# A change to a kernel

A Trainium2 kernel in Tile. Each change is traced through the code before it is run; then its result is given, and at the end why.

## The inputs

From the reference program:

~~~python
kernel_name = 'mk_gnn_ffn_d1_gnn_r8_1ae234'
~~~

The reference program's inputs, by name, type and shape:

~~~text
x: float32 [6250, 512]
src: int32 [100000]
dst: int32 [100000]
edge_attr_8: float32 [100000, 8]
L0_gnn_Wq: float32 [512, 512]
L0_gnn_bq: float32 [512]
L0_gnn_Wk: float32 [512, 512]
L0_gnn_bk: float32 [512]
L0_gnn_Wv: float32 [512, 512]
L0_gnn_bv: float32 [512]
L0_gnn_Wo: float32 [512, 512]
L0_gnn_bo: float32 [512]
L0_ffn_Wa: float32 [3, 160, 160]
L0_ffn_ba: float32 [3, 160]
L0_ffn_Ws: float32 [3, 160, 160]
L0_ffn_bs: float32 [3, 160]
~~~

## The kernel

This version passes the check below. Parts that the changes do not touch are left out, as marked.

~~~python
import math
from contextlib import ExitStack
import concourse.bass as bass
import concourse.tile as tile
from concourse import mybir
from concourse.ap import dram_disjoint_views
from concourse._compat import with_exitstack
F32 = mybir.dt.float32
I32 = mybir.dt.int32
BF16 = mybir.dt.bfloat16
AF = mybir.ActivationFunctionType
OP = mybir.AluOpType
AX = mybir.AxisListType
ET = mybir.EngineType
PSUM = bass.MemoryType.PSUM
DRAM = bass.MemoryType.DRAM
P = 128
NEG = -1e30
FLOOR = -1e29
EPS = 1e-5
LOB = 17
OFF = 2048
LOM = (1 << LOB) - 1
ROW = 9
GB = 4
TK = 512
LA = 2
CAP = [34] + [25, 24, 23, 22, 21, 21, 20, 20, 20, 19, 19, 19] + [18] * 5 + [17] * 4 + [16] * 5 \
    + [15] * 5 + [14] * 4 + [13] * 4 + [12] * 3 + [11] * 3 + [10, 9, 8]
PART = 12
CG = 16
# ... lines 32 to 35 left out
):
    nc = tc.nc
    N, D = x.shape
    E = src.shape[0]
    H = edge_attr.shape[1]
    DK = D // H
    KC = D // P
    GE = Wa.shape[1]
    assert D == 512 and H == 8 and GE == 160
    NB = -(-N // P)
    NP = NB * P
    CE = -(-E // P)
    REM = E - (P - 1) * CE
    LO = 1024
    NK = P * LO
    assert 0 < REM <= CE and CE + NB <= LO and NB <= 64 and P * CE < LOM and NP + OFF < (1 << 14)
    assert len(CAP) == NB and N > (NB - 1) * P
    SCALE = 1.0 / math.sqrt(DK)
    PARTS = ((0, 112), (112, P - 1))
    LASTR = N - (NB - 1) * P
    const = ctx.enter_context(tc.tile_pool(name="const", bufs=1))
    dram = ctx.enter_context(tc.tile_pool(name="dram", bufs=1, space=DRAM))
    def ctile(shape, name, dt=F32, pool=const):
        return pool.tile(shape, dt, tag=name, name=name)
# ... lines 60 to 66 left out
    nc.vector.tensor_copy(part, part_i)
    ident = ctile([P, P], "ident")
    nc.vector.tensor_scalar(ident, iota, part, None, op0=OP.is_equal)
    eps = ctile([P, 1], "eps")
    nc.vector.memset(eps, EPS)
# ... lines 72 to 81 left out
    def on_all(a, start, n):
        return bass.AP(tensor=a.tensor, offset=a.offset + start, ap=[[0, P], [1, n]])
    def gather(dst_t, table, idx):
        nc.gpsimd.indirect_dma_start(
            out=dst_t, out_offset=None, in_=table,
            in_offset=bass.IndirectOffsetOnAxis(ap=idx, axis=0))
    ow = ctx.enter_context(tc.tile_pool(name="ow", bufs=1))
# ... lines 89 to 102 left out
    def zeros(shape, name):
        t = ctile(shape, name, pool=ow)
        nc.gpsimd.memset(t, 0.0)
        return t
    w0 = zeros([8, (NC4 + 1) * P], "w0")
    w2 = zeros([P, NC4 + 1, 2 * NC4], "w2")
    b0 = ctile([P, NC4 + 1], "b0", pool=ow)
    b1 = ctile([P, NC4 + 1], "b1", pool=ow)
    b2 = ctile([P, NC4, 2], "b2", pool=ow)
    w1mm = [ctile([P, P], f"w1mm{s}", pool=ow) for s in range(2)]
# ... lines 113 to 119 left out
    def sort_rows(a, o, l):
        pat = "p (h w l) -> p h w l"
        av, ov = a.rearrange(pat, w=2, l=l), o.rearrange(pat, w=2, l=l)
        nc.vector.tensor_tensor(ov[:, :, 0, :], av[:, :, 0, :], av[:, :, 1, :], op=OP.min)
        nc.vector.tensor_tensor(ov[:, :, 1, :], av[:, :, 0, :], av[:, :, 1, :], op=OP.max)
    def flip_rows(a, o, m):
        av, ov = a.rearrange("p (h m) -> p h m", m=m), o.rearrange("p (h m) -> p h m", m=m)
        h = m // 2
        nc.vector.tensor_tensor(ov[:, :, :h], av[:, :, :h], av[:, :, m - 1:h - 1:-1], op=OP.min)
        nc.vector.tensor_tensor(ov[:, :, h:], av[:, :, h:], av[:, :, h - 1::-1], op=OP.max)
    def sort_all(bufs, nh, nl, sgn, alt, psum, tick):
# ... lines 131 to 135 left out
        def steps(v, todo):
            nonlocal cur
            for i, (f, l) in enumerate(todo):
                f(v[cur], v[1 - cur], l)
                cur = 1 - cur
                tick(len(todo) - 1 - i)
        def falling(n):
            return [(sort_rows, 1 << j) for j in range(n - 1, -1, -1)]
        nlb = nl.bit_length() - 1
        steps(lv, [st_ for k in range(1, nlb + 1)
                   for st_ in [(flip_rows, 1 << k)] + falling(k - 1)])
        for d in range(1, nh.bit_length()):
            for j0 in range(0, nj, 4):
                j1 = min(j0 + 4, nj)
                pt = psum.tile([P, 4 * P], F32, tag="st", name="st")
                for j in range(j0, j1):
                    nc.tensor.transpose(pt[:, (j - j0) * nh:(j - j0 + 1) * nh],
                                        lv[cur][:, j * P:(j + 1) * P], ident[:nh, :nh])
                nc.vector.tensor_tensor(
                    hv[1 - cur][:, j0 * nh:j1 * nh].rearrange("p (j h) -> p j h", h=nh),
# ... lines 156 to 159 left out
            for j0 in range(0, nj, 4):
                j1 = min(j0 + 4, nj)
                pt = psum.tile([P, 4 * P], F32, tag="st", name="st")
                for j in range(j0, j1):
                    nc.tensor.transpose(pt[:nh, (j - j0) * P:(j - j0 + 1) * P],
                                        hv[cur][:, j * nh:(j + 1) * nh], ident)
                nc.vector.tensor_copy(lv[1 - cur][:, j0 * P:j1 * P], pt[:nh, :(j1 - j0) * P])
            cur = 1 - cur
            steps(lv, falling(nlb))
        return lv[cur]
    with tc.tile_pool(name="sort", bufs=1, side="right") as sp, \
            tc.tile_pool(name="node", bufs=1, side="right") as wp, \
            tc.tile_pool(name="node2", bufs=2, side="right") as np2, \
            tc.tile_pool(name="sps", bufs=2, space=PSUM) as sps, \
            tc.tile_pool(name="nps", bufs=2, space=PSUM) as nps, \
# ... lines 175 to 190 left out
        nc.vector.tensor_scalar(twice, part, float(P - 1), float(CE - REM), op0=OP.is_equal,
                                op1=OP.mult)
        nc.vector.tensor_scalar(num_i, num_i, twice, None, op0=OP.subtract)
        nc.vector.tensor_scalar(col_i, col_i, twice, float(NP + OFF), op0=OP.is_lt, op1=OP.mult)
        nc.vector.tensor_scalar(ki[:, CE:], src_i[:, CE:], float(OFF), None, op0=OP.add)
# ... lines 196 to 213 left out
        SG = 7
        NG = -(-NB // SG)
# ... lines 216 to 220 left out
        def nrows(b):
            return min(P, N - b * P)
        def load_x(b):
            xts[b] = np2.tile([P, D], F32, tag="xt", name="xt", bufs=3 * SG)
            nc.sync.dma_start(xts[b][:nrows(b)], x[b * P:b * P + nrows(b)])
# ... lines 226 to 232 left out
        def load_row(row):
            t = np2.tile([65, D], F32, tag="row", name="row", bufs=2)
            nc.gpsimd.memset(t, 0.0)
            for i in S3:
                nc.sync.dma_start(t[i:i + 1], row.rearrange("(o n) -> o n", o=1))
            return t
        def split(o, t, n):
            m = S3[2] + n
            nc.vector.memset(o, 0.0)
            h = np2.tile([66, D], BF16, tag="half", name="half", bufs=2)
            nc.vector.tensor_copy(h[:m], t)
            nc.vector.tensor_copy(o[0:n], h[0:n])
            nc.vector.tensor_tensor(t, t, h[:m], op=OP.subtract)
            h = np2.tile([66, D], BF16, tag="half", name="half", bufs=2)
            nc.vector.tensor_copy(h[:m], t)
            nc.vector.tensor_copy(o[32:32 + n], h[32:32 + n])
            nc.vector.tensor_tensor(t, t, h[:m], op=OP.subtract)
            nc.vector.tensor_copy(o[64:64 + n], t[64:64 + n])
        split(bk3, load_row(bk), 1)
        for b in range(SG, 2 * SG):
            load_x(b)
        def stats(b):
            r = nrows(b)
            jk = np2.tile([P, D], F32, tag="jk", name="jk", bufs=1)
            nc.scalar.activation(jk[:r], xts[b][:r], AF.Copy, scale=-1.0 / D,
                                 accum_out=mean[:r, b:b + 1])
            jk = np2.tile([P, D], F32, tag="jk", name="jk", bufs=1)
            nc.scalar.activation(jk[:r], xts[b][:r], AF.Square, bias=mean[:r, b:b + 1], scale=1.0,
                                 accum_out=rstd[:r, b:b + 1])
        def group_sd(g):
            g0, g1 = g * SG, min(g * SG + SG, NB)
            nc.scalar.activation(rstd[:, g0:g1], rstd[:, g0:g1], AF.Sqrt, bias=eps, scale=1.0 / D)
        def group_rstd(g):
            g0, g1 = g * SG, min(g * SG + SG, NB)
            nc.vector.reciprocal(rstd[:, g0:g1], rstd[:, g0:g1])
            nc.vector.tensor_tensor(shft[:, g0:g1], mean[:, g0:g1], rstd[:, g0:g1], op=OP.mult)
        def norm(b):
            r = nrows(b)
            xn = np2.tile([P, D], F32, tag="xn", name="xn", bufs=4)
            xt = xts.pop(b)
            nc.sync.dma_start(xx_d[b * P:b * P + r, :D], xt[:r])
            nc.scalar.activation(xn[:r], xt[:r], AF.Identity, bias=shft[:r, b:b + 1],
                                 scale=rstd[:r, b:b + 1])
            nc.sync.dma_start(xx_d[b * P:b * P + r, D:], xn[:r])
            return xn
        def turn(b, xn):
            r = nrows(b)
            pt = nps.tile([P, KC, P], F32, tag="tr", name="tr")
            for c in range(KC):
                nc.tensor.transpose(pt[:, c, :r], xn[:r, c * P:(c + 1) * P], ident[:r, :r])
            xnT = np2.tile([P, KC, P], F32, tag="xnT", name="xnT", bufs=3)
            nc.scalar.copy(xnT[:, :, :r], pt[:, :, :r])
            return xnT
        def node_work():
# ... lines 287 to 294 left out
            for b in range(NB):
# ... lines 296 to 299 left out
                kvt = np2.tile([P, 2 * D], F32, tag="kvt", name="kvt", bufs=6)
                for i, nm_ in enumerate("kv"):
                    pm = nps.tile([P, D], F32, tag="mm", name="pm", bufs=4)
# ... lines 303 to 307 left out
                    if i == 0:
                        nc.tensor.matmul(pm[:r], ones3[:, :r], bk3, start=False, stop=True)
                        yield
                    nc.scalar.copy(kvt[:r, i * D:(i + 1) * D], pm[:r])
                nc.sync.dma_start(kv_d[b * P:b * P + r], kvt[:r])
                del xnT[b]
                if b + 3 < NB:
                    xn[b + 3] = norm(b + 3)
                for _ in range(3 if seen < b + 2 * SG else 1):
                    if seen < NB:
                        stats(seen)
# ... lines 319 to 324 left out
                if b == 3:
                    group_rstd(1)
                elif (b + 6) % SG == 0 and 2 <= (b + 6) // SG < NG:
                    group_rstd((b + 6) // SG)
                yield
        CB = 196
        eg_cm = tc.tile_pool(name="edge", bufs=2, side="right")
# ... lines 332 to 335 left out
        def load_edges(c0):
            c1 = min(c0 + CB, CE)
            bt = eg.tile([P, CB, H], F32, tag="bt", name="bt")
            dt_ = eg.tile([P, CB], I32, tag="dt", name="dt")
# ... lines 340 to 346 left out
            if last:
# ... lines 348 to 350 left out
                nc.sync.dma_start(dt_[P - 1:, :last], dst[r0:r0 + last].rearrange(
                    "(p c) -> p c", p=1))
            return bt, dt_, c0, c1
        def load_step(s, w):
            wn = eg.tile([P, 2, GE], F32, tag="wn", name="wn")
            nc.sync.dma_start(wn[:, 0, :], w[1, :P, :])
            nc.sync.dma_start(wn[:R2, 1, :], w[1, P:, :])
            return wn
        rows = []
        def other_work():
# ... lines 361 to 365 left out
            yield
            chunks = list(range(0, CE, CB))
            cur = load_edges(chunks[0])
            for i in range(6):
                yield
            for i in range(len(chunks)):
                nxt = load_edges(chunks[i + 1]) if i + 1 < len(chunks) else None
                for _ in range(5):
                    yield
                bt, dt_, c0, c1 = cur
                R = eg.tile([P, CB, ROW], F32, tag="R", name="R")
# ... lines 377 to 393 left out
            for i in S3:
                nc.gpsimd.tensor_copy(bv3[:, :, i], bvc)
                nc.gpsimd.memset(one3[:, i + 1:i + 2], 1.0)
            wns = [load_step(s, w) for s, w in enumerate((Wa, Ws))]
            for s, (w, b_) in enumerate(((Wa, ba), (Ws, bs))):
                for p_ in range(2):
                    c = 2 * s + p_
                    cl = slice(c * R2, (c + 1) * R2)
                    with nc.allow_non_contiguous_dma(reason="a few columns of small matrices"):
# ... lines 403 to 410 left out
                        nc.sync.dma_start(w2[cl, NC4, 2 * c:2 * c + 2], wc[P:])
                        for l, bt in ((0, b0), (1, b1)):
                            bc = b_[l].rearrange("(p n) -> p n", n=1)
                            nc.sync.dma_start(bt[:, c:c + 1], bc[:P])
                            nc.sync.dma_start(bt[cl, NC4:], bc[P:])
                        nc.sync.dma_start(b2[:, c, :], on_all(b_, 2 * GE + 100, 2))
                    yield
            for _ in range(6):
                yield
            pb = nps.tile([P, D], F32, tag="tr", name="pb")
            for c in range(KC):
                nc.tensor.matmul(pb[:66], bv3[:, c, :], wo[:, c, :], start=(c == 0), stop=False)
            nc.tensor.matmul(pb[:66], one3, bor, start=False, stop=True)
            bot = ctile([66, D], "bot", pool=wp)
            nc.scalar.copy(bot, pb[:66])
            rows.extend([(bq3, bqt, 1), (bo3, bot, 2)])
            yield
            for s, wn in enumerate(wns):
                pt = [nps.tile([P, D], F32, tag="tr", name="ptw") for _ in range(2)]
                for ic, (i0, ni) in enumerate(((0, P), (P, R2))):
                    nc.tensor.transpose(pt[ic][:ni, :P], wn[:, 0, i0:i0 + ni], ident)
                    nc.tensor.transpose(pt[ic][:ni, P:GE], wn[:R2, 1, i0:i0 + ni], ident[:R2, :R2])
                nc.scalar.copy(w1mm[s], pt[0][:, :P])
                for p_ in range(2):
# ... lines 435 to 445 left out
        def work(units):
            count[1] += units
            while count[1] >= 1:
                count[1] -= 1
                next(nodes, None)
        def tick(left):
            count[0] += 1
            if count[0] > 12 and left > 1:
                work(2.2 if left < 11 else 1.7)
            if count[0] % 3 == 0:
                next(others, None)
# ... lines 457 to 461 left out
        gp = ctx2.enter_context(tc.tile_pool(name="gr", bufs=7, side="right"))
# ... lines 463 to 466 left out
        dg = ctile([P, P], "dg", pool=sp)
        nc.vector.tensor_scalar(dg, ident, F0, None, op0=OP.mult)
        ones = ctile([P, P], "ones", pool=sp)
        nc.gpsimd.memset(ones, 1.0)
        pF = sps.tile([P, 4 * P], F32, tag="st", name="pF")
        nc.tensor.matmul(pF[:, :P], ones, dg, start=True, stop=True)
        Fr = ctile([P, P], "Fr", pool=sp)
        nc.vector.tensor_copy(Fr, pF[:, :P])
# ... lines 475 to 481 left out
        for c0 in range(0, NB, SG):
            n = min(SG, NB - c0)
            cmp = gp.tile([P, SG, P], F32, tag="gr", name="cmp")
# ... lines 485 to 492 left out
        for b in range(NB):
            gr = gp.tile([P, LO], F32, tag="gr", name="gr")
# ... lines 495 to 501 left out
        pP = sps.tile([P, 4 * P], F32, tag="st", name="pP")
        nc.tensor.transpose(pP[:64, :P], Pn, ident)
        nc.tensor.transpose(pP[:NB, P:P + 1], Pn[0:1, 1:NB + 1], ident[0:1, 0:1])
        PT = ctile([64, P + 1], "PT", pool=sp)
        nc.vector.tensor_copy(PT[:, :P], pP[:64, :P])
        nc.vector.tensor_copy(PT[:NB, P:], pP[:NB, P:P + 1])
        dgT = ctile([64, P], "dgT", pool=sp)
        nc.vector.tensor_tensor(dgT[:NB], PT[:NB, 1:], PT[:NB, :P], op=OP.subtract)
        nc.vector.tensor_scalar(dgT[:NB], dgT[:NB], -1.0, None, op0=OP.add)
        dgT_i = ctile([64, P], "dgT_i", I32, pool=sp)
# ... lines 512 to 519 left out
        pT = sps.tile([P, 4 * P], F32, tag="st", name="pT")
        nc.tensor.transpose(pT[:, :64], srt2, ident[:64, :64])
        pk_i = ctile([P, 64], "pk_i", I32, pool=sp)
        nc.vector.tensor_copy(pk_i, pT[:, :64])
# ... lines 524 to 541 left out
    with nc.allow_non_contiguous_dma(reason="columns of a small table"):
        over = nc.values_load(over_i[0:1, 0:1], min_val=0, max_val=1,
                              skip_runtime_bounds_check_because="it is the result of a comparison")
    main = dict(reuse_waits="tile")
    ap_ = ctx.enter_context(tc.tile_pool(name="ap", bufs=2, **main))
    kvp = ctx.enter_context(tc.tile_pool(name="kvp", bufs=11, **main))
    o2 = ctx.enter_context(tc.tile_pool(name="o2", bufs=1, **main))
    ops = ctx.enter_context(tc.tile_pool(name="ops", bufs=2, space=PSUM, **main))
    def decode(kg, first, C, f0, t, nbuf, ids=None):
        kgi = kg.bitcast(I32)
        fl = ap_.tile([P, first + C], I32, tag="fl" + t, name="fl", bufs=min(nbuf, 2))
        nc.vector.tensor_scalar(fl, kgi, LOB, None, op0=OP.logical_shift_right)
        if ids is not None:
            nc.vector.tensor_copy(f0, fl[:, 0:1])
            nc.vector.tensor_scalar(ids, fl[:, 0:1], float(-OFF), None, op0=OP.add)
        neg = ap_.tile([P, C], F32, tag="neg" + t, name="neg", bufs=nbuf)
        nc.vector.tensor_scalar(neg, fl[:, first:], f0, NEG, op0=OP.not_equal, op1=OP.mult)
        eid = ap_.tile([P, C], I32, tag="eid" + t, name="eid", bufs=nbuf)
        nc.vector.tensor_scalar(eid, kgi[:, first:], LOM, None, op0=OP.bitwise_and)
        return neg, eid
    turn_ = [0, 0]
    assert CG * H <= P
    pp = ops.tile([P, 4 * P], F32, tag="pp", name="pp", bufs=1)
    def softmax(lg, rec, neg, m0, den0):
        n = lg.shape[1]
        nc.vector.scalar_tensor_tensor(lg, lg, SCALE, rec[:, :, 1:], op0=OP.mult, op1=OP.add)
        nc.vector.tensor_tensor(lg, lg, neg[:, :, None].to_broadcast([P, n, H]), op=OP.add)
        m = ap_.tile([P, H], F32, tag="m", name="m", bufs=3)
        nc.vector.tensor_reduce(m, lg.rearrange("p c h -> p h c"), AX.X, OP.max)
        if m0 is None:
            nc.vector.tensor_scalar(m, m, FLOOR, None, op0=OP.max)
        else:
            nc.vector.tensor_tensor(m, m, m0, op=OP.max)
        nc.vector.tensor_tensor(lg, lg, m[:, None, :].to_broadcast([P, n, H]), op=OP.subtract)
        nc.scalar.activation(lg, lg, AF.Exp)
        turn_[1] ^= 1
        p_ps = pp[:, (2 + turn_[1]) * P:(2 + turn_[1]) * P + n * H].rearrange(
            "p (c h) -> p c h", h=H)
        nc.scalar.copy(p_ps, lg)
        den = ap_.tile([P, H], F32, tag="den", name="den", bufs=3)
        nc.vector.tensor_reduce(den, lg.rearrange("p c h -> p h c"), AX.X, OP.add)
        cor = None
        if m0 is not None:
            cor = ap_.tile([P, H], F32, tag="cor", name="cor")
            nc.vector.tensor_tensor(cor, m0, m, op=OP.subtract)
            nc.scalar.activation(cor, cor, AF.Exp)
            nc.vector.tensor_tensor(den0, den0, cor, op=OP.mult)
            nc.vector.tensor_tensor(den, den, den0, op=OP.add)
        return m, den, cor, p_ps
    def heads(t):
        return t.rearrange("p (h d) -> p h d", h=H)
    def add_to(y, p_y, cor):
        nc.vector.tensor_tensor(y, y, cor[:, :, None].to_broadcast([P, H, DK]), op=OP.mult)
        nc.vector.tensor_tensor(y, y, heads(p_y), op=OP.add)
    def divide(y, sums, den):
        turn_[0] ^= 1
        some = some3[turn_[0]]
        nc.vector.tensor_scalar(some[:, 0:65:32], den[:, 0:1].to_broadcast([P, 3]), 0.5, None,
                                op0=OP.is_gt)
        nc.vector.tensor_scalar(den, den, 0.5, None, op0=OP.max)
        nc.vector.reciprocal(den, den)
        nc.vector.tensor_tensor(
            y, sums, den[:, :, None].to_broadcast([P, H, DK]), op=OP.mult)
        return some, pp[:66, turn_[0] * P:(1 + turn_[0]) * P]
    def scatter(dst_t, src_t, idx, rows):
        nc.gpsimd.indirect_dma_start(
            out=dst_t, out_offset=bass.IndirectOffsetOnAxis(ap=idx[:rows], axis=0),
            in_=src_t[:rows], in_offset=None)
    def project(xg, s_):
        pt = ops.tile([P, KC, P], F32, tag="tr", name="tr", bufs=1)
        for c in range(KC):
            nc.tensor.transpose(pt[:, c, :], xg[:, D + c * P:D + (c + 1) * P], ident)
        xT = o2.tile([P, KC, P], F32, tag="xT", name="xT", bufs=2)
        nc.scalar.copy(xT, pt)
        yield
        q = s_["q"] = ops.tile([P, D], F32, tag="q", name="q")
        for c in range(KC):
            nc.tensor.matmul(q, xT[:, c, :], wq[:, c, :], start=(c == 0), stop=False)
        nc.tensor.matmul(q, ones3, bq3, start=False, stop=True)
    def dots(kvt, n, q, dot, s):
        k = kvt[:, :n, :D]
        nc.vector.tensor_tensor(k, k, q[:, None, :].to_broadcast([P, n, D]), op=OP.mult)
        nc.vector.tensor_reduce(
            dot[:, s:s + n, :], k.rearrange("p s (h d) -> p s h d", h=H), AX.X, OP.add)
    def weigh(kvt, n, p, p_ps, s, on_act):
        v = kvt[:, :n, D:].rearrange("p s (h d) -> p s h d", h=H)
        if on_act:
            for i in range(n):
                for h in range(H):
                    nc.scalar.mul(v[:, i, h], v[:, i, h], p[:, s + i, h:h + 1])
        else:
            nc.vector.tensor_tensor(
                v, v, p_ps[:, s:s + n, :, None].to_broadcast([P, n, H, DK]), op=OP.mult)
    def attend_out(y, some, xg, x1, mv):
        pt = ops.tile([P, KC, P], F32, tag="tr", name="tr", bufs=1)
        yf = y.rearrange("p h d -> p (h d)")
        for c in range(KC):
            nc.tensor.transpose(pt[:, c, :], yf[:, c * P:(c + 1) * P], ident)
        nc.tensor.transpose(some[1], some[0], ident)
        yT = o2.tile([P, KC, P], F32, tag="xT", name="yT", bufs=2)
        nc.scalar.copy(yT, pt)
        sT = o2.tile([66, P], BF16, tag="sT", name="sT", bufs=2)
        nc.scalar.copy(sT, some[1])
        yield
        pm = ops.tile([P, D], F32, tag="mm", name="pm2")
        for c in range(KC):
            nc.tensor.matmul(pm, yT[:, c, :], wo[:, c, :], start=(c == 0), stop=False)
        nc.tensor.matmul(pm, sT, bo3, start=False, stop=True)
        yield
        yield
        nc.vector.tensor_tensor(x1, pm, xg[:, :D], op=OP.add)
        st = o2.tile([P, 6], F32, tag="st", name="st", bufs=2)
        nc.vector.bn_stats(st, x1)
        nc.vector.bn_aggr(mv, st)
    def alu(x1, mv, n):
        sd = o2.tile([P, GB], F32, tag="sd", name="sd", bufs=2)
        nc.scalar.activation(sd[:, :n], mv[:, :n, 1], AF.Sqrt, bias=eps, scale=1.0)
        yield
        nc.vector.reciprocal(sd[:, :n], sd[:, :n])
        nb_ = o2.tile([P, GB], F32, tag="nb", name="nb", bufs=2)
        nc.vector.scalar_tensor_tensor(nb_[:, :n], mv[:, :n, 0], -1.0, sd[:, :n],
                                       op0=OP.mult, op1=OP.mult)
        s1 = o2.tile([P, GB], F32, tag="s1", name="s1", bufs=2)
        nc.vector.tensor_scalar(s1[:, :n], sd[:, :n], 1.0, None, op0=OP.add)
        xn = o2.tile([P, GB, P], F32, tag="xn", name="xn")
        for j in range(n):
            nc.vector.tensor_scalar(
                xn[:, j], x1[:, j, :P], mv[:, j, 0:1], sd[:, j:j + 1], op0=OP.subtract, op1=OP.mult)
            nc.scalar.activation(x1[:, j], x1[:, j], AF.Identity, bias=nb_[:, j:j + 1],
                                 scale=s1[:, j:j + 1])
        ntok = n * P
        yield
        sc = o2.tile([P, GB, 4 * 16], F32, tag="sc", name="sc")
# ... lines 675 to 677 left out
        nm = o2.tile([P, GB, 4], F32, tag="nm", name="nm")
        nc.vector.tensor_reduce(
            nm[:, :n], sc[:, :n].rearrange("p j (q k) -> p j q k", q=4), AX.X, OP.max)
        nz = o2.tile([P, GB, 4], F32, tag="nz", name="nz")
        nc.vector.tensor_scalar(nz[:, :n], nm[:, :n], 0.0, None, op0=OP.is_gt)
        nc.vector.tensor_scalar(nm[:, :n], nm[:, :n], -1.0, 16.0, op0=OP.mult, op1=OP.add)
        ft = o2.tile([P, GB, 2, 4], F32, tag="ft", name="ft")
# ... lines 685 to 690 left out
        pf = ops.tile([P, D], F32, tag="tr", name="pf", bufs=1)
        for j in range(n):
            nc.tensor.transpose(
                pf[:8, j * P:(j + 1) * P], ft[:, j].rearrange("p a f -> p (a f)"), ident)
        yield
        fT = o2.tile([8, GB * P], F32, tag="fT", name="fT")
        nc.vector.tensor_copy(fT[:, :ntok], pf[:8, :ntok])
        yf = o2.tile([8, GB * P], F32, tag="yf", name="yf")
        yield
        for t0 in range(0, ntok, TK):
            t1 = min(t0 + TK, ntok)
            nt = t1 - t0
            h1 = o2.tile([P, NC4 + 1, TK], F32, tag="h1", name="h1")
            for c in range(NC4 + 1):
                pm = ops.tile([P, D], F32, tag="mm", name="pm3")
                nc.tensor.matmul(pm[:, :nt], w0[:, c * P:(c + 1) * P], fT[:, t0:t1],
                                 start=True, stop=True)
                nc.scalar.activation(h1[:, c, :nt], pm[:, :nt], AF.Relu,
                                     bias=b0[:, c:c + 1], scale=1.0)
                if c % 2:
                    yield
            yield
            h2 = o2.tile([P, NC4 + 1, TK], F32, tag="h2", name="h2")
            for c in range(NC4 + 1):
                if c < NC4:
                    terms = [(w1mm[c // 2], c), (w1lm[c], NC4)]
                else:
                    terms = [(w1ml[k], k) for k in range(NC4)] + [(w1ll, NC4)]
                pm = ops.tile([P, D], F32, tag="mm", name="pm4")
                for i, (w, k) in enumerate(terms):
                    nc.tensor.matmul(pm[:, :nt], w, h1[:, k, :nt],
                                     start=(i == 0), stop=(i == len(terms) - 1))
                nc.scalar.activation(h2[:, c, :nt], pm[:, :nt], AF.Relu,
                                     bias=b1[:, c:c + 1], scale=1.0)
                if c % 2:
                    yield
            yield
            p3 = ops.tile([P, D], F32, tag="mm", name="p3")[:8]
            for c in range(NC4 + 1):
                nc.tensor.matmul(p3[:, :nt], w2[:, c, :], h2[:, c, :nt],
                                 start=(c == 0), stop=(c == NC4))
            yield
            nc.vector.tensor_copy(yf[:, t0:t1], p3[:, :nt])
        py = ops.tile([P, D], F32, tag="mm", name="py")[:, :GB * 8].rearrange(
            "p (j s k) -> p j s k", s=2, k=4)
        for j in range(n):
            nc.tensor.transpose(py[:, j].rearrange("p s k -> p (s k)"),
                                yf[:, j * P:(j + 1) * P], ident[:8, :8])
        yield
        fl = o2.tile([P, GB, 3], F32, tag="fl2", name="fl")
        nc.vector.tensor_scalar(fl[:, :n], xn[:, :n, 0:3], 0.5, None, op0=OP.is_gt)
        md = o2.tile([P, GB, 2], F32, tag="md", name="md")
        nc.vector.tensor_tensor(
            md[:, :n], fl[:, :n, 1:3], fl[:, :n, 0:1].to_broadcast([P, n, 2]), op=OP.mult)
        na = o2.tile([P, GB], F32, tag="na", name="na")
        nc.vector.tensor_scalar(na[:, :n], fl[:, :n, 1], -1.0, 1.0, op0=OP.mult, op1=OP.add)
        nc.vector.tensor_tensor(md[:, :n, 1], md[:, :n, 1], na[:, :n], op=OP.mult)
        ac = o2.tile([P, GB], F32, tag="ac", name="ac")
        nc.vector.tensor_tensor(ac[:, :n], md[:, :n, 0], md[:, :n, 1], op=OP.add)
        ys = o2.tile([P, GB, 2, 4], F32, tag="ys", name="ys")
# ... lines 751 to 756 left out
        yr = o2.tile([P, GB, 2, 2], F32, tag="yr", name="yr")
        nc.vector.tensor_tensor(
            yr[:, :n].rearrange("p j a k -> p j (a k)"), ys[:, :n, 0], ys[:, :n, 1], op=OP.add)
        de = o2.tile([P, GB, 33], F32, tag="de", name="de")
        nc.vector.scalar_tensor_tensor(
            de[:, :n, 32], yr[:, :n, 1, 1], 0.5, ac[:, :n], op0=OP.is_gt, op1=OP.mult)
        dg = o2.tile([P, GB, 2], F32, tag="dg", name="dg")
# ... lines 764 to 776 left out
    views = dram_disjoint_views(out, NB)
    st = {}
    def fetch_keys(b):
        C = CAP[b]
        t, nbuf = ("0", 1) if b == 0 else ("", LA + 3)
        kg = ap_.tile([P, C + 1], F32, tag="kg" + t, name="kg", bufs=min(nbuf, 3))
        gather(kg, words, pos_i[:, b:b + 1])
        st[b] = dict(kg=kg)
    def read_keys(b):
        C = CAP[b]
        t, nbuf = ("0", 1) if b == 0 else ("", LA + 3)
        f0 = ap_.tile([P, 1], F32, tag="f0", name="f0")
        neg, eid = decode(st[b]["kg"], 1, C, f0, t, nbuf, ids=nid[:, b:b + 1])
        rec = ap_.tile([P, C, ROW], F32, tag="rec" + t, name="rec", bufs=min(nbuf, LA + 2))
        st[b].update(neg=neg, rec=rec, eid=eid, left=list(range(C)))
    def fetch_rec(b, n):
        s_ = st[b]
        for s in s_["left"][:n]:
            gather(s_["rec"][:, s, :], rec_d, s_["eid"][:, s:s + 1])
        s_["left"] = s_["left"][n:]
    ends = {}
    def fetch_nodes(b):
        if b - 4 in ends:
            run(ends.pop(b - 4))
        xg = ap_.tile([P, 2 * D], F32, tag="xg", name="xg", bufs=4)
        gather(xg, xx_d, nid[:, b:b + 1])
        st[b]["xg"] = xg
    going = []
    alus = []
    groups = {}
    def pump(more=False):
        for g in list(going) + alus[:1] + (alus[:1] if more else []):
            if next(g, True):
                for l in (going, alus):
                    if g in l:
                        l.remove(g)
    def run(g):
        while alus and g in alus and g is not alus[0]:
            run(alus[0])
        for _ in g:
            pass
        for l in (going, alus):
            if g in l:
                l.remove(g)
    def group_end(g, n):
        x1, mv, _ = groups[g]
        for _ in alu(x1, mv, n):
            yield
        for _ in range(4):
            yield
        for j in range(n):
            yield
            scatter(views[g + j], x1[:, j], nid[:, g + j:g + j + 1],
                    LASTR if g + j == NB - 1 else P)
    first = (NB - 2) % GB or GB
    heads_of = [0] + list(range(first, NB - 2, GB)) + [NB - 2]
    head = {b: max(g for g in heads_of if g <= b) for b in range(NB)}
    def start_group(g):
        i = heads_of.index(g)
        if i > 1 and heads_of[i - 2] in groups:
            run(groups.pop(heads_of[i - 2])[2])
        groups[g] = [o2.tile([P, GB, D], F32, tag="x1", name="x1", bufs=2),
                     o2.tile([P, GB, 2], F32, tag="mv", name="mv", bufs=2), None]
    def part_end(b, i, parts, p_y, cor, den):
        yield
        s_ = st[b]
        if i:
            y = s_["y"]
            nc.vector.tensor_tensor(y, y, cor[:, :, None].to_broadcast([P, H, DK]), op=OP.mult)
        yield
        yield
        if i:
            nc.vector.tensor_tensor(y, y, heads(p_y), op=OP.add)
        else:
            y = s_["y"] = o2.tile([P, H, DK], F32, tag="y", name="y", bufs=2)
            if parts > 1:
                nc.scalar.copy(y, heads(p_y))
        if i < parts - 1:
            return
        some = divide(y, y if i else heads(p_y), den)
        yield
        g = head[b]
        if g == b:
            start_group(g)
        x1, mv, _ = groups[g]
        for _ in attend_out(y, some, s_["xg"], x1[:, b - g], mv[:, b - g]):
            yield
        del st[b]
        if b == NB - 1 or head[b + 1] != g:
            groups[g][2] = group_end(g, b - g + 1)
            alus.append(groups[g][2])
    with tc.manual_schedule(engines={ET.PE, ET.Activation, ET.DVE, ET.Pool}):
        for b in range(LA + 2):
            fetch_keys(b)
            read_keys(b)
            if 0 < b <= LA:
                fetch_rec(b - 1, P)
        fetch_nodes(0)
        run(project(st[0]["xg"], st[0]))
        for b in range(NB):
            C = CAP[b]
            s_ = st[b]
            rec, q = s_["rec"], s_["q"]
            ahead = b + LA if b + LA < NB else None
            parts = -(-C // PART)
            m = den = None
            for i in range(parts):
                s0, s1 = C * i // parts, C * (i + 1) // parts
                n_ = s1 - s0
                dot = ap_.tile([P, n_, H], F32, tag="dot", name="dot", bufs=2)
                kvs = []
                for s in range(s0, s1, 2):
                    n = min(2, s1 - s)
                    kvt = kvp.tile([P, 2, 2 * D], F32, tag="kv", name="kv")
                    for k in range(n):
                        gather(kvt[:, k, :], kv_d, rec[:, s + k, 0:1].bitcast(I32))
                    kvs.append((kvt, n, s - s0))
                    if ahead is not None:
                        fetch_rec(ahead, 2)
                    if s == s0 and i == 0:
                        if b + LA + 2 < NB:
                            fetch_keys(b + LA + 2)
                        if b + 1 < NB:
                            fetch_nodes(b + 1)
                    pump(b > NB - 12)
                    if s == s0 and i == parts - 1 and b + 1 < NB:
                        pj = project(st[b + 1]["xg"], st[b + 1])
                        going.append(pj)
                    dots(kvt, n, q, dot, s - s0)
                    if s == s0 + 2 and i == parts - 1 and b + LA + 2 < NB:
                        read_keys(b + LA + 2)
                if i == parts - 1 and ahead is not None:
                    fetch_rec(ahead, P)
                m, den, cor, p_ps = softmax(dot, rec[:, s0:s1], s_["neg"][:, s0:s1], m, den)
                p_y = ops.tile([P, D], F32, tag="p_y", name="p_y")
                for k, (kvt, n, s) in enumerate(kvs):
                    weigh(kvt, n, dot, p_ps, s, k % 4 == 1)
                    for j in range(n):
                        nc.tensor.matmul(p_y, ident, kvt[:, j, D:], start=(s + j == 0),
                                         stop=(s + j == n_ - 1))
                ends[b] = part_end(b, i, parts, p_y, cor, den)
                going.append(ends[b])
            if b + 1 < NB:
                run(pj)
        while going or alus:
            pump()
    def general(b, rows):
        pc = o2.tile([P, 1], I32, tag="g_pc", name="pc")
        with nc.allow_non_contiguous_dma(reason="a column of a small table"):
            nc.sync.dma_start(pc, pos_d.rearrange("(b p) -> p b", p=P)[:, b])
        k0 = o2.tile([P, 1], F32, tag="g_k0", name="k0")
        gather(k0, words, pc)
        f_i = o2.tile([P, 1], I32, tag="g_f", name="f_i")
        nc.vector.tensor_scalar(f_i, k0.bitcast(I32), LOB, None, op0=OP.logical_shift_right)
        f0 = o2.tile([P, 1], F32, tag="g_f0", name="f0")
        nc.vector.tensor_copy(f0, f_i)
        ids = o2.tile([P, 1], I32, tag="g_id", name="ids")
        nc.vector.tensor_scalar(ids, f_i, float(-OFF), None, op0=OP.add)
        dg_i = o2.tile([P, 1], I32, tag="g_dg", name="dg_i")
        gather(dg_i, deg_d.rearrange("(m n) -> m n", n=1), ids)
        dg_f = o2.tile([P, 1], F32, tag="g_df", name="dg_f")
        nc.vector.tensor_copy(dg_f, dg_i)
        pt = ops.tile([P, D], F32, tag="tr", name="ptg", bufs=1)
        nc.tensor.transpose(pt[0:1, :P], dg_f, ident)
        nr = o2.tile([1, 1], F32, tag="g_nr", name="nr")
        nc.vector.tensor_reduce(nr, pt[0:1, :P], AX.X, OP.max)
        nr_i = o2.tile([1, 1], I32, tag="g_ni", name="nr_i")
        nc.vector.tensor_scalar(nr_i, nr, 1.0, float(CG - 1), op0=OP.max, op1=OP.add)
        nc.vector.tensor_scalar(nr_i, nr_i, CG.bit_length() - 1, None, op0=OP.logical_shift_right)
        xg = ap_.tile([P, 2 * D], F32, tag="xg", name="xgg", bufs=4)
        gather(xg, xx_d, ids)
        s_ = {}
        run(project(xg, s_))
        q = s_["q"]
        y = o2.tile([P, H, DK], F32, tag="y", name="y", bufs=2)
        nc.vector.memset(y, 0.0)
        m = o2.tile([P, H], F32, tag="g_m", name="m")
        nc.vector.memset(m, FLOOR)
        den = o2.tile([P, H], F32, tag="g_d", name="den")
        nc.vector.memset(den, 0.0)
        rounds = nc.values_load(
            nr_i[0:1, 0:1], min_val=1, max_val=-(-E // CG),
            skip_runtime_bounds_check_because="no node has more edges than there are")
        with tc.For_i(0, rounds, 1):
            nc.vector.tensor_scalar(pc, pc, 1.0, float(NK - CG), op0=OP.add, op1=OP.min)
            kg = ap_.tile([P, CG], F32, tag="kg", name="kgg", bufs=3)
            gather(kg, words, pc)
            nc.vector.tensor_scalar(pc, pc, float(CG - 1), None, op0=OP.add)
            neg, eid = decode(kg, 0, CG, f0, "", LA + 3)
            rec = ap_.tile([P, CG, ROW], F32, tag="rec", name="recg", bufs=LA + 2)
            for s in range(CG):
                gather(rec[:, s, :], rec_d, eid[:, s:s + 1])
            dot = ap_.tile([P, CG, H], F32, tag="dot", name="dotg", bufs=2)
            kvs = []
            for s in range(0, CG, 2):
                kvt = kvp.tile([P, 2, 2 * D], F32, tag="kv", name="kvg")
                for i in range(2):
                    gather(kvt[:, i, :], kv_d, rec[:, s + i, 0:1].bitcast(I32))
                kvs.append((kvt, 2, s))
                dots(kvt, 2, q, dot, s)
            mx, dx, cor, p_ps = softmax(dot, rec, neg, m, den)
            nc.vector.tensor_copy(m, mx)
            nc.vector.tensor_copy(den, dx)
            p_y = ops.tile([P, D], F32, tag="p_y", name="p_yg")
            for kvt, n, s in kvs:
                weigh(kvt, n, dot, p_ps, s, False)
                for j in range(n):
                    nc.tensor.matmul(p_y, ident, kvt[:, j, D:], start=(s + j == 0),
                                     stop=(s + j == CG - 1))
            add_to(y, p_y, cor)
        some = divide(y, y, den)
        mv = o2.tile([P, GB, 2], F32, tag="mv", name="mv", bufs=2)
        x1 = o2.tile([P, GB, D], F32, tag="x1", name="x1", bufs=2)
# ... lines 990 to 996 left out
_INS = ['x', 'src', 'dst', 'edge_attr_8', 'L0_gnn_Wq', 'L0_gnn_bq', 'L0_gnn_Wk', 'L0_gnn_bk', 'L0_gnn_Wv',
        'L0_gnn_bv', 'L0_gnn_Wo', 'L0_gnn_bo', 'L0_ffn_Wa', 'L0_ffn_ba', 'L0_ffn_Ws', 'L0_ffn_bs']
def kernel(**inputs):
    import numpy as _np
    import concourse.bacc as _bacc
    import concourse.tile as _tile
    from concourse import mybir as _mybir
    from concourse.bass_utils import run_bass_kernel_spmd as _run
    nc = _bacc.Bacc("TRN2", target_bir_lowering=False, num_devices=1)
    arrays, args = {}, []
    for name in _INS:
        a = _np.ascontiguousarray(inputs[name])
        arrays[f"in_{name}_dram"] = a
        args.append(nc.dram_tensor(f"in_{name}_dram", a.shape, _mybir.dt.from_np(a.dtype), kind="ExternalInput").ap())
    shape = inputs["x"].shape
    args.append(nc.dram_tensor("out_0_dram", shape, _mybir.dt.float32, kind="ExternalOutput").ap())
    with _tile.TileContext(nc) as tc:
        gnn_ffn_kernel(tc, *args)
    r = _run(nc, [arrays], core_ids=[0])
    return r.results[0]["out_0_dram"]
~~~

## The check

Each version is built for the chip and then run in the instruction-level simulator with its race detector on. The run must end, and the outputs must be finite and agree with the reference within bounds. A version can fail by a data race, a semaphore race, a deadlock, NaN or inf, wrong values, a read of memory that it has not written, or a refusal by the build. The simulator fills memory that was never written with NaN and refuses most reads of bytes that still belong to an earlier tile. Tile gives a tile its slot at its first write; tiles of one tag take their slots in the order in which the code first writes them, while other ready work may be reordered; a deadlock over slots is found when the kernel is built.

## Change 1, to the kernel above

~~~diff
--- before.py
+++ after.py
@@ -1,5 +1,6 @@
 import math
 from contextlib import ExitStack
+from functools import partial
 import concourse.bass as bass
 import concourse.tile as tile
 from concourse import mybir
@@ -562,11 +563,11 @@
     turn_ = [0, 0]
     assert CG * H <= P
     pp = ops.tile([P, 4 * P], F32, tag="pp", name="pp", bufs=1)
-    def softmax(lg, rec, neg, m0, den0):
+    def softmax(lg, rec, neg, m0):
         n = lg.shape[1]
         nc.vector.scalar_tensor_tensor(lg, lg, SCALE, rec[:, :, 1:], op0=OP.mult, op1=OP.add)
         nc.vector.tensor_tensor(lg, lg, neg[:, :, None].to_broadcast([P, n, H]), op=OP.add)
-        m = ap_.tile([P, H], F32, tag="m", name="m", bufs=3)
+        m = ap_.tile([P, H], F32, tag="m", name="m", bufs=4)
         nc.vector.tensor_reduce(m, lg.rearrange("p c h -> p h c"), AX.X, OP.max)
         if m0 is None:
             nc.vector.tensor_scalar(m, m, FLOOR, None, op0=OP.max)
@@ -578,16 +579,19 @@
         p_ps = pp[:, (2 + turn_[1]) * P:(2 + turn_[1]) * P + n * H].rearrange(
             "p (c h) -> p c h", h=H)
         nc.scalar.copy(p_ps, lg)
+        cor = None
+        if m0 is not None:
+            cor = ap_.tile([P, H], F32, tag="cor", name="cor", bufs=3)
+            nc.vector.tensor_tensor(cor, m0, m, op=OP.subtract)
+            nc.scalar.activation(cor, cor, AF.Exp)
+        return m, cor, p_ps
+    def total(lg, cor, den0):
         den = ap_.tile([P, H], F32, tag="den", name="den", bufs=3)
         nc.vector.tensor_reduce(den, lg.rearrange("p c h -> p h c"), AX.X, OP.add)
-        cor = None
-        if m0 is not None:
-            cor = ap_.tile([P, H], F32, tag="cor", name="cor")
-            nc.vector.tensor_tensor(cor, m0, m, op=OP.subtract)
-            nc.scalar.activation(cor, cor, AF.Exp)
+        if cor is not None:
             nc.vector.tensor_tensor(den0, den0, cor, op=OP.mult)
             nc.vector.tensor_tensor(den, den, den0, op=OP.add)
-        return m, den, cor, p_ps
+        return den
     def heads(t):
         return t.rearrange("p (h d) -> p h d", h=H)
     def add_to(y, p_y, cor):
@@ -649,6 +653,7 @@
         nc.tensor.matmul(pm, sT, bo3, start=False, stop=True)
         yield
         yield
+        yield
         nc.vector.tensor_tensor(x1, pm, xg[:, :D], op=OP.add)
         st = o2.tile([P, 6], F32, tag="st", name="st", bufs=2)
         nc.vector.bn_stats(st, x1)
@@ -701,14 +706,23 @@
             t1 = min(t0 + TK, ntok)
             nt = t1 - t0
             h1 = o2.tile([P, NC4 + 1, TK], F32, tag="h1", name="h1")
+            made = []
+            def relu(h, b_):
+                for c, pm in made:
+                    nc.scalar.activation(h[:, c, :nt], pm[:, :nt], AF.Relu,
+                                         bias=b_[:, c:c + 1], scale=1.0)
+                made.clear()
             for c in range(NC4 + 1):
+                if c % 2 == 0:
+                    relu(h1, b0)
                 pm = ops.tile([P, D], F32, tag="mm", name="pm3")
                 nc.tensor.matmul(pm[:, :nt], w0[:, c * P:(c + 1) * P], fT[:, t0:t1],
                                  start=True, stop=True)
-                nc.scalar.activation(h1[:, c, :nt], pm[:, :nt], AF.Relu,
-                                     bias=b0[:, c:c + 1], scale=1.0)
+                made.append((c, pm))
                 if c % 2:
                     yield
+            yield
+            relu(h1, b0)
             yield
             h2 = o2.tile([P, NC4 + 1, TK], F32, tag="h2", name="h2")
             for c in range(NC4 + 1):
@@ -716,19 +730,23 @@
                     terms = [(w1mm[c // 2], c), (w1lm[c], NC4)]
                 else:
                     terms = [(w1ml[k], k) for k in range(NC4)] + [(w1ll, NC4)]
+                if c % 2 == 0:
+                    relu(h2, b1)
                 pm = ops.tile([P, D], F32, tag="mm", name="pm4")
                 for i, (w, k) in enumerate(terms):
                     nc.tensor.matmul(pm[:, :nt], w, h1[:, k, :nt],
                                      start=(i == 0), stop=(i == len(terms) - 1))
-                nc.scalar.activation(h2[:, c, :nt], pm[:, :nt], AF.Relu,
-                                     bias=b1[:, c:c + 1], scale=1.0)
+                made.append((c, pm))
                 if c % 2:
                     yield
+            yield
+            relu(h2, b1)
             yield
             p3 = ops.tile([P, D], F32, tag="mm", name="p3")[:8]
             for c in range(NC4 + 1):
                 nc.tensor.matmul(p3[:, :nt], w2[:, c, :], h2[:, c, :nt],
                                  start=(c == 0), stop=(c == NC4))
+            yield
             yield
             nc.vector.tensor_copy(yf[:, t0:t1], p3[:, :nt])
         py = ops.tile([P, D], F32, tag="mm", name="py")[:, :GB * 8].rearrange(
@@ -736,6 +754,7 @@
         for j in range(n):
             nc.tensor.transpose(py[:, j].rearrange("p s k -> p (s k)"),
                                 yf[:, j * P:(j + 1) * P], ident[:8, :8])
+        yield
         yield
         fl = o2.tile([P, GB, 3], F32, tag="fl2", name="fl")
         nc.vector.tensor_scalar(fl[:, :n], xn[:, :n, 0:3], 0.5, None, op0=OP.is_gt)
@@ -804,8 +823,8 @@
     going = []
     alus = []
     groups = {}
-    def pump(more=False):
-        for g in list(going) + alus[:1] + (alus[:1] if more else []):
+    def pump():
+        for g in list(going) + alus[:1]:
             if next(g, True):
                 for l in (going, alus):
                     if g in l:
@@ -865,6 +884,20 @@
         if b == NB - 1 or head[b + 1] != g:
             groups[g][2] = group_end(g, b - g + 1)
             alus.append(groups[g][2])
+    waiting = []
+    def sums(b, i, parts, dot, cor, p_ps, kvs, n_):
+        s_ = st[b]
+        den = s_["den"] = total(dot, cor, s_.get("den"))
+        p_y = ops.tile([P, D], F32, tag="p_y", name="p_y")
+        for k, (kvt, n, s) in enumerate(kvs):
+            weigh(kvt, n, dot, p_ps, s, k % 4 == 1)
+            for j in range(n):
+                nc.tensor.matmul(p_y, ident, kvt[:, j, D:], start=(s + j == 0),
+                                 stop=(s + j == n_ - 1))
+            if b > NB - 12 and k % 2:
+                pump()
+        ends[b] = part_end(b, i, parts, p_y, cor, den)
+        going.append(ends[b])
     with tc.manual_schedule(engines={ET.PE, ET.Activation, ET.DVE, ET.Pool}):
         for b in range(LA + 2):
             fetch_keys(b)
@@ -879,7 +912,7 @@
             rec, q = s_["rec"], s_["q"]
             ahead = b + LA if b + LA < NB else None
             parts = -(-C // PART)
-            m = den = None
+            m = None
             for i in range(parts):
                 s0, s1 = C * i // parts, C * (i + 1) // parts
                 n_ = s1 - s0
@@ -898,26 +931,25 @@
                             fetch_keys(b + LA + 2)
                         if b + 1 < NB:
                             fetch_nodes(b + 1)
-                    pump(b > NB - 12)
+                    pump()
                     if s == s0 and i == parts - 1 and b + 1 < NB:
                         pj = project(st[b + 1]["xg"], st[b + 1])
                         going.append(pj)
                     dots(kvt, n, q, dot, s - s0)
+                    if s == s0:
+                        for f in waiting:
+                            f()
+                        waiting.clear()
                     if s == s0 + 2 and i == parts - 1 and b + LA + 2 < NB:
                         read_keys(b + LA + 2)
                 if i == parts - 1 and ahead is not None:
                     fetch_rec(ahead, P)
-                m, den, cor, p_ps = softmax(dot, rec[:, s0:s1], s_["neg"][:, s0:s1], m, den)
-                p_y = ops.tile([P, D], F32, tag="p_y", name="p_y")
-                for k, (kvt, n, s) in enumerate(kvs):
-                    weigh(kvt, n, dot, p_ps, s, k % 4 == 1)
-                    for j in range(n):
-                        nc.tensor.matmul(p_y, ident, kvt[:, j, D:], start=(s + j == 0),
-                                         stop=(s + j == n_ - 1))
-                ends[b] = part_end(b, i, parts, p_y, cor, den)
-                going.append(ends[b])
+                m, cor, p_ps = softmax(dot, rec[:, s0:s1], s_["neg"][:, s0:s1], m)
+                waiting.append(partial(sums, b, i, parts, dot, cor, p_ps, kvs, n_))
             if b + 1 < NB:
                 run(pj)
+        for f in waiting:
+            f()
         while going or alus:
             pump()
     def general(b, rows):
@@ -974,7 +1006,8 @@
                     gather(kvt[:, i, :], kv_d, rec[:, s + i, 0:1].bitcast(I32))
                 kvs.append((kvt, 2, s))
                 dots(kvt, 2, q, dot, s)
-            mx, dx, cor, p_ps = softmax(dot, rec, neg, m, den)
+            mx, cor, p_ps = softmax(dot, rec, neg, m)
+            dx = total(dot, cor, den)
             nc.vector.tensor_copy(m, mx)
             nc.vector.tensor_copy(den, dx)
             p_y = ops.tile([P, D], F32, tag="p_y", name="p_yg")
~~~

### Trace

1. Hunks in order.
 - `partial` is imported.
 - `softmax` loses `den0`; `m` goes to 4 buffers, `cor` to 3. The sum moves into `total`, which makes `den` (3 buffers).
 - `attend_out` gains a yield between writing `pm2` (PSUM tag "mm") and its DVE add.
 - `alu` defers its Relus through `made`/`relu`, so "mm" tiles `pm3`, `pm4` live over a yield; extra yields follow `p3` and `py`.
 - `pump` loses `more`.
 - `sums` takes `total`, `weigh`, the `p_y` matmuls and the `part_end` creation. It runs from `waiting` after the first `dots` of the next part, or after the loop.
 - `general` calls `total` itself.

2. Does delaying `sums` starve "kv" (11 buffers)? A part has at most 12 edges, 6 tiles. The next part writes one tile, runs its `dots`, then `for f in waiting: f()` emits the last readers. That is 7 live tiles. In the last part of the kernel the list runs after the loop. Closed.

3. Is `dot` overwritten early? It has 2 buffers. Part k+1 writes its own at `dots`, then `sums` of part k reads the older one. Part k+2 comes after that read. `p_ps` alternates by `turn_[1] ^= 1`, and `sums` k is emitted before softmax k+1. The partial binds its arguments at creation, so loop variables do not leak.

4. `den`, `cor`, `m`, `p_y`: `den` of part k is last used by `divide` in the fourth step of `part_end`, or by the next `total`. With CAP 13 the parts hold 3 and 4 pairs, so at least 3 pumps separate two `sums`. Part k+3 is 9 or more pumps away, and 3 `den` buffers hold. `cor` is read at the second step, with 3 buffers. `p_y` k is read by step 4 and p_y k+2 comes at least 7 pumps later there. `y`, made at step 4 of part 0, precedes its use at step 2 of part 1: in CAP 13 four pumps lie between the two `sums`. These close.

5. `st[b]` in `sums`: `del st[b]` is in the last `part_end`, which is created only by that block's last `sums`. `s_.get("den")` gives None for the first part, matching `cor` None there. `general` passes `cor` and `den`, and `m` is copied only after softmax. Closed.

6. The remaining item is "mm", 2 buffers by the pool `ops`, shared by `pm2`, `pm3`, `pm4`, `p3`, `py`. Before the change each `pm3`/`pm4` was followed at once by its activation, so `alu` held at most one slot over a yield and `attend_out` the other. Now c=0 and c=1 are both written, then `yield`; the readers come at `if c % 2 == 0: relu(h1, b0)` of the following step. Two `alu` tiles plus one `pm2` is three tiles for two slots. Can the third matmul's wait be satisfied?

7. `tc.manual_schedule` names PE, Activation, DVE and Pool, so each engine runs in the order of the code. If PE waits for a slot freed by a later Relu, ACT must reach that Relu without needing a PE instruction behind the wait. `pump` serves `going` before `alus[:1]`, so anything in `going` is emitted ahead of the Relus. `project` there emits PE transposes and then `nc.scalar.copy(xT, pt)` on ACT. Does its first step fall in such a round?

8. Count rounds. `part_end` (last part): steps 1–3 lead to the fourth, which divides; step 5 transposes; step 6 writes `pm2`; steps 7 and 8 only yield; step 9 adds on DVE, ends and appends the group's `alu`. `pm2` holds a slot from step 6 to step 9. `alu`, by its printed yields: a1 Sqrt, a2 the norm, a3 `pf`, a4 `fT`, a5 h1 c=0,1, a6 Relu and c=2,3, a7 Relu and c=4, a8 Relu, a9 h2 c=0,1, a10 Relu and c=2,3.

9. First group. CAP has 1+12+5+4+5+5+4+4+3+3+3 = 49 entries, so NB is 49, `first` is 3 and the group is blocks 0–2. Block 3 has CAP 23: 11 and 12 edges, 6 pairs each. `sums` of block 2 runs at pair 1 of part 0. Pairs 2–6 give steps 1–5, pairs 1–4 of part 1 steps 6–9, and pairs 5 and 6 are a1 and a2.

10. Block 4 has CAP 22: 6 and 6 pairs. Pair 1 of part 0 is a3; then `sums` of block 3 appends its last `part_end`. Pairs 2–6 give its steps 1–5 beside a4–a8. Pair 1 of part 1 is step 6 beside a9: PE gets the `pm2` matmuls (one slot), h2 c=0 (the other), then c=1, which finds no slot. `pj` is appended after that pump.

11. Pair 2 of part 1: step 7 emits nothing, `pj` emits its transposes on PE and the `xT` copy on ACT, then a10 emits Relu of c=0. PE stands at c=1 until the Relu of c=0 frees a slot (or `pm2` is added two rounds later). ACT stands at the `xT` copy, whose transposes are behind c=1 on PE. The Relu is behind that copy. `pm2`'s add, at step 9, is on DVE, behind this part's remaining `dots`, which need only gathers and the present `q`. Could DVE reach it and free the slot?

12. Step 9 is pair 4 of part 1. DVE work before it is the `dots` of pairs 1–3, `read_keys`, and any DVE work of `alu` and other generators. `part_end` of block 4's part 0 is appended at pair 1 of part 1, after that pump. Its steps 1–3 come at pairs 2–4 and emit nothing on DVE, as i is 0. `alu` a10 and a11 add no DVE work. So this `pm2` add can be reached, and step 11's cycle opens: the add frees a slot for c=1. Step 11's conclusion was too strong; the wait is long but satisfiable in this group.

13. After that add, another group must be tried. Blocks 3–6 end, then block 7 (CAP 20, 5 and 5 pairs): `pm2` of block 7 is 10 rounds after that of block 6, whose step 9 is R, so it lands at R+7, beside a7. At a6 c=2 and c=3 held both slots. In the a7 round `pm2` waits for Relu c=2 or c=3. With 5-pair parts (block 8, CAP 20), steps 1–4 are pairs 2–5, step 5 pair 1 of part 1, step 6 pair 2, and `pj` takes its first step in that same round, behind `pm2` in `going`. PE stands at `pm2`; the `xT` copy on ACT needs the transposes behind it; Relu c=2 and c=3 are behind the copy. Both slots' only readers are those Relus, so no DVE add helps. The cycle is closed.

14. Lines of `alu` are left out and hidden yields would shift these rounds. The groups repeat with many offsets, so some meeting stays likely. No unordered access, unwritten read or wrong arithmetic was found. The forecast is a slot deadlock over "mm", found at the build.

Verdict before the run: it deadlocks (chance of passing: 12 in 100).

### Result

The version deadlocked.

~~~text
DeadlockException: Deadlock detected!
Tile pm2_6397 (needed by I-6398, InstMatmult from kernel.py::652) is waiting for a slot of tag 'mm' of pool 'ops' (bufs=2); all of that tag's slots are held by pm3_6345, pm3_6347.
Tile kv_6726 (needed by I-6729, InstDMACopy from kernel.py::86) is waiting for a slot of tag 'kv' (without tag= or offset=, a tile's tag is its name) of pool 'kvp' (bufs=11); all of that tag's slots are held by kv_6319, kv_6384, kv_6428, kv_6453, kv_6469, kv_6506, kv_6572, kv_6595, kv_6612, kv_6633, kv_6662.
If the tiles on a line above must be live at the same time, raise bufs= for their tag or give some of them another tag.
  line 1046, in kernel: with _tile.TileContext(nc) as tc:
~~~

## Trying a fix

Step 13 found this: pm2_6397 waits on "mm" (bufs=2), held by pm3_6345 and pm3_6347, whose Relus are deferred over a yield. The full kv slots (kv_6726) follow. `alu` must carry one tile over a yield in both layers, since the printed PSUM tags already fill eight banks.

~~~diff
--- before.py
+++ after.py
@@ -714,6 +714,5 @@
                 made.clear()
             for c in range(NC4 + 1):
-                if c % 2 == 0:
-                    relu(h1, b0)
+                relu(h1, b0)
                 pm = ops.tile([P, D], F32, tag="mm", name="pm3")
                 nc.tensor.matmul(pm[:, :nt], w0[:, c * P:(c + 1) * P], fT[:, t0:t1],
@@ -731,6 +730,5 @@
                 else:
                     terms = [(w1ml[k], k) for k in range(NC4)] + [(w1ll, NC4)]
-                if c % 2 == 0:
-                    relu(h2, b1)
+                relu(h2, b1)
                 pm = ops.tile([P, D], F32, tag="mm", name="pm4")
                 for i, (w, k) in enumerate(terms):
~~~

Each Relu is now emitted before the next `pm3` or `pm4` is written, so `alu` carries one tile over a yield. With one `pm2`, each new tile finds a slot whose readers are already emitted. Last `sums` of neighbouring blocks lie at least four pumps apart, so two `pm2` do not overlap. `p3` and `py` are single. The remaining risk is `pf` in the one "tr" slot over a yield; its copy follows in the next round and needs nothing behind the waiting transposes. Chance of passing: 85 in 100.

The patched version passed the check.

The pass bears out the "mm" fault; the patched version was not run on a chip. The patch cures it without undoing the change, giving up the deferral of c=0 and c=2 in each layer; c=1, 3 and 4 stay deferred. "must carry one tile" is too strong: at most one, and none would do. The `h2` hunk was not tested alone. `pf`, in the one "tr" slot, still crosses a yield before its DVE copy.

## Why change 1 failed

A slot comes free only after its tile's last reader, because Tile's release of a tile depends on every access to it, and under `tc.manual_schedule` an engine keeps code order. So a first write needs a slot whose readers do not stand behind that write. Before the change each activation in `alu` followed its matmul before any `yield`, and that order protected these lines.

On a chip. The build stops while the instructions are being ordered, so no program exists and nothing reaches a chip.

The trace in hindsight. Step 13 decided it. The held kv ids fit its pairing: five from 6319 to 6469, five from 6506 to 6633, then 6662, as in 5-pair parts with `pm2` after the second pair.

Step 12 is incomplete: "DVE work before it is the `dots` of pairs 1–3, `read_keys`" omits `total` and `weigh`, which `sums` emits at pair 1. Both have their inputs ready, so its conclusion stands, and it rightly withdraws step 11's cycle.

Steps 8 to 13 rest on the printed yields of `alu`, with lines left out. The message supports the pairing but does not name `project`, so that link stays likely. The patched version removes the double hold whatever stands ahead of the Relus on ACT.

To carry over. When a change moves a tile's reader past a `yield` in interleaved generators under a manual schedule, count every generator's live tiles of that tag against its bufs, and check what precedes the delayed reader on its engine.
